# A change to a kernel

A Trainium2 kernel in raw Bass. Each change is traced through the code before it is run; then its result is given, and at the end why.

## The inputs

The reference program's inputs, by name, type and shape:

~~~text
x: float32 [8, 32, 512, 512]
L0_conv_finsler_params: float32 [32, 6]
L1_conv_w_ck: float32 [1, 32]
L1_conv_b_ck: float32 [1]
L1_conv_w_cq: float32 [32, 32]
L1_conv_b_cq: float32 [32]
L1_conv_w_sk: float32 [32, 32]
L1_conv_b_sk: float32 [32]
L1_conv_w_sq: float32 [32, 32]
L1_conv_b_sq: float32 [32]
L1_conv_w_f: float32 [32, 64]
L1_conv_b_f: float32 [32]
~~~

## The kernel

This version passes the check below. Parts that the changes do not touch are left out, as marked.

~~~python
from contextlib import ExitStack
import numpy as np
import concourse.bass as bass
from concourse import mybir
ALU = mybir.AluOpType
ACT = mybir.ActivationFunctionType
F32 = mybir.dt.float32
BF16 = mybir.dt.bfloat16
I32 = mybir.dt.int32
AX_X = mybir.AxisListType.X
RMAX = bass.bass_isa.ReduceOp.max
B, C, H, W = 8, 32, 512, 512
HW = H * W
P = 128
PAIRS = B // 2
R = 5
KS = 2 * R + 1
TAPS = KS * KS - 1
QUARTERS = 4
BANDS = P // (2 * QUARTERS)
TR, TC = H // BANDS, W // QUARTERS
HR, HC = TR + 2 * R, TC + 2 * R
BLK = TR * TC
XLEN = HR * HC + 12
CENTRE = R * HC + R
GC = 16
EPS = 1e-5
NEG = -1e30
ALPHA = 0.65
# ... lines 30 to 38 stand in the diff
OFFS = 24.0
KCAP = 16.5
AT = 4096
# ... lines 42 to 45 left out
BW = 32
MT = AT // BW
QB = TAPS // QUARTERS
CONSTS = 2 + 5 * 4 + 2 * 4 + 3 * 4 + 2
_W = dict(ident=P, same=P, qfold=P, bd=P, img=2, fold=32, sel=8 * P, iota=TAPS, radial=TAPS, offq=QB)
# ... lines 51 to 55 left out
def shape_constants():
# ... lines 57 to 75 left out
    off = (yy + R) * HC + xx + R
# ... lines 77 to 82 left out
def build(nc, x, fp, w_ck, b_ck, w_cq, b_cq, w_sk, b_sk, w_sq, b_sq, w_f, b_f, cst_d, basis_d, tie_d, out):
    x1_d = nc.dram_tensor("x1_scratch", [B, C, H, W], F32, kind="Internal").ap()
    ktab_d = nc.dram_tensor("ktab_scratch", [C, 2 * TAPS], F32, kind="Internal").ap()
    otab_d = nc.dram_tensor("otab_scratch", [C, TAPS], I32, kind="Internal").ap()
    with ExitStack() as ctx:
        def sb(name, shape, dt=F32):
            return ctx.enter_context(nc.sbuf_tensor(name, shape, dt))
        def sem(name):
            return ctx.enter_context(nc.semaphore(name))
        xt = [sb(f"xt{s}", [P, XLEN]) for s in range(2)]
        accf = sb("acc_first", [P, BLK])
        acc = [sb(f"acc{s}", [P, BLK]) for s in range(2)]
        junk = sb("junk", [P, HR // 2 * HC], BF16)
        pst = sb("stat_tile", [P, BLK])
# ... lines 97 to 114 left out
        pacc = sb("pacc", [P, 2, 3])
# ... lines 116 to 118 left out
        px = [sb(f"px{i}", [P, C]) for i in range(2)]
        p1 = [sb(f"p1{i}", [P, C]) for i in range(2)]
        csum = sb("csum", [P, C, 2])
        atab = sb("atab", [P, 8, 8])
        tb = sb("tb", [P, 4, C])
        tb4 = sb("tb4", [P, 4, QUARTERS, C])
        cols = sb("cols", [P, 4, 2])
        st = sb("st", [P, 8, C])
        wf = sb("weights", [P, 9, P])
        wsq, wcq, wf1, wf2, wck, wckp, ipw, wtmp = (wf[:, i, :] for i in range(8))
        wv, wa, wb = (sb(n, [P, P]) for n in ("wv", "wa", "wb"))
        bcol = sb("bcol", [P, 5])
        ones = sb("ones", [P, P])
# ... lines 132 to 144 left out
        pp = sb("pp", [32, BW])
        (W_SUM, W_NORM, W_INV, W_ALPHA, W_IALPHA, W_IDEN, WS_SUM, RM, BIASV, BIASZ, SKSUM, ASUM, ZC, KP, UC,
         REL, GATE, RG, R5, BIASO, TMP, WCOL, WRC, C_EK) = range(24)
        def cc(i):
            return col[:, i:i + 1]
        def const(name):
            return cst[:, CO[name][0]:CO[name][1]]
        ident = const("ident")
        sel = const("sel").rearrange("p (k m) -> p k m", k=8)
        ps_mix = ctx.enter_context(nc.psum_tensor("ps_mix", [P, CH], F32))
        ps_y = ctx.enter_context(nc.psum_tensor("ps_y", [P, CH], F32))
        ps_g = ctx.enter_context(nc.psum_tensor("ps_g", [P, CH], F32))
        ps_col = ctx.enter_context(nc.psum_tensor("ps_col", [P, 512], F32))
        ps_t = ctx.enter_context(nc.psum_tensor("ps_t", [P, 512], F32))
        small = ps_t[:, P:512]
# ... lines 160 to 170 left out
        tap_done = sem("tap_done")
        junk_w = sem("junk_w")
        sums_in = sem("sums_in")
# ... lines 174 to 177 left out
        mix_out = sem("mix_out")
        xs_step = sem("xs_step")
        csum_ready = sem("csum_ready")
# ... lines 181 to 186 stand in the diff
        at_in = [sem(f"at_in{s}") for s in range(2)]
        at_free = [sem(f"at_free{s}") for s in range(2)]
        z_ready = sem("z_ready")
# ... lines 190 to 196 left out
        wj_set = sem("wj_set")
        out_st = [sem(f"out_st{s}") for s in range(2)]
        to_pe = sem("to_pe")
        to_act = sem("to_act")
        to_pool = sem("to_pool")
        pe_small = sem("pe_small")
        act_small = sem("act_small")
        dve_small = sem("dve_small")
# ... lines 205 to 212 stand in the diff
            eng.wait_ge(semaphore, value)
            eng.sem_inc(passed, 1)
        def schedule():
            for g in range(PAIRS + 1):
                for blk in range(4):
                    yield g, blk
        def halo_loads(eng, g, c, s):
            X = xt[s][:, 0:HR * HC].rearrange("p (r c) -> p r c", c=HC)
            img = x.rearrange("b c h w -> c b h w")
            for q in range(QUARTERS):
# ... lines 223 to 226 left out
                src = img[bass.ds(c, 1), 2 * g:2 * g + 2, :, :]
                p0 = 32 * q
                eng.dma_start(X[p0:p0 + 2, R:HR, lo:hi],
                              src[0, :, 0:TR + R, col0:col0 + n]).then_inc(x_in[s], 16)
                for m in range(2):
                    base = src[0, m, TR - R:TR - R + HR, col0:col0 + n]
                    mid = bass.AP(base.tensor, base.offset, [[TR * W, BANDS - 2], [W, HR], [1, n]])
# ... lines 234 to 243 stand in the diff
            base = a[b].rearrange("c h w -> c (h w)")[:, bass.ds(t * AT, AT)]
            return bass.AP(base.tensor, base.offset, [[HW // QUARTERS, QUARTERS], [HW, C], [1, AT]])
        @block.sync
        def _(sp):
            for s in from_one:
                sp.sem_inc(s, 1)
            sp.dma_start(cst[:, :], cst_d).then_inc(const_in, 16)
            sp.dma_start(basis[:, :], basis_d).then_inc(const_in, 16)
            for i, (w, lo) in enumerate(((w_sq, 0), (w_cq, 0), (w_f, 0), (w_f, 32), (w_sk, 0))):
                for q in range(QUARTERS):
                    sp.dma_start(wraw[:, i, 32 * q:32 * q + 32], w[:, lo:lo + 32]).then_inc(const_in, 16)
            with nc.allow_non_contiguous_dma("a few hundred elements, once"):
                for q in range(QUARTERS):
                    sp.dma_start(wckr[:, 32 * q:32 * q + 32], w_ck).then_inc(const_in, 16)
                    sp.dma_start(fpt[:, 32 * q:32 * q + 32], fp.rearrange("c k -> k c")).then_inc(const_in, 16)
                for i, b in enumerate((b_sq, b_cq, b_f)):
                    for q in range(4):
                        sp.dma_start(bcol[32 * q:32 * q + 32, i:i + 1],
                                     b.rearrange("(c a) -> c a", a=1)).then_inc(const_in, 16)
                sp.dma_start(bcol[:, 3:4], bass.AP(b_ck.tensor, b_ck.offset, [[0, P], [1, 1]])).then_inc(const_in, 16)
                sp.dma_start(bcol[0:32, 4:5], b_sk.rearrange("(c a) -> c a", a=1)).then_inc(const_in, 16)
            sp.dma_start(accf[:, 0:QB * TAPS], tie_d).then_inc(tie_in, 16)
# ... lines 266 to 278 stand in the diff
                img, phase = divmod(blk, 2)
                if g > 0 and blk == 0:
                    for s in range(2):
                        sp.wait_ge(x1_st[s], STORES * (C // 2) * g + 1)
                def attention_loads(i, u, g=g, blk=blk, img=img, phase=phase):
                    k = 2 * i + u
                    ls = ((g - 1) * 4 + blk) * 8 + k
                    stored = ((g - 1) * 2 + img) * 8 + (k if phase == 1 else 0)
                    for s in range(2):
                        sp.wait_ge(at_free[s], ls + 1)
                        sp.wait_ge(out_st[s], 16 * stored + 1)
                        sp.dma_start(at[s][:, :], tile_of(x1_d, 2 * (g - 1) + img, 2 * k + s)).then_inc(at_in[s], 16)
                def body(i, u, g=g, blk=blk):
                    if g == PAIRS:
                        attention_loads(i, u)
                        return
                    i2 = 4 * blk + i
                    c = 2 * i2 + u
                    sp.wait_ge(x_free[u], g * (C // 2) + i2 + 1)
                    krs = bass.AP(ktab_d.tensor, 0, [[2 * TAPS, C], [1, 2 * TAPS]])[bass.ds(c, 1), :]
                    sp.dma_start(krow[:, u, :], bass.AP(krs.tensor, krs.offset, [[0, P], [1, 2 * TAPS]])
                                 ).then_inc(row_in[u], 16)
                    sp.dma_start(orow[:, u, :], otab_d[bass.ds(c, 1), :]).then_inc(row_in[u], 16)
                    halo_loads(sp, g, c, u)
# ... lines 303 to 309 stand in the diff
            pool.memset(ones[:, :], 1.0).then_inc(filled, 1)
            pool.memset(xt[0][:, :], NEG).then_inc(filled, 1)
            pool.memset(xt[1][:, :], NEG).then_inc(filled, 1)
            pool.memset(cc(C_EK), -2.0 * OFFS).then_inc(filled, 1)
            to_pool_n = 0
            for g, blk in schedule():
                img, phase = divmod(blk, 2)
# ... lines 317 to 328 stand in the diff
                    if g < PAIRS:
                        own_wait(pool, cur_free[u], g * (C // 2) + i2 + 1)
                        pool.tensor_copy(cur[:, u, :], stat[:, bass.ds(c, 1), :].rearrange("p a k -> p (a k)")
# ... lines 332 to 337 stand in the diff
                        b = 2 * (g - 1) + img
                        if phase == 1:
                            kb = ((g - 1) * 2 + img) * 8 + k
                            own_wait(pool, g_ready, 8 * kb + 1)
                            pool.tensor_copy(selk[:, u, :], sel[:, bass.ds(k, 1), :].rearrange("p a m -> p (a m)")
                                             ).then_inc(selk_set, 1)
                    if g < PAIRS:
                        own_wait(pool, sums_in, n + 1 + 1)
                        pool.tensor_tensor(bnd[:, 0:2], ex[:, u, 0:4:2], ex[:, u, 1:4:2], ALU.add).then_inc(bnd_step, 1)
                        own_wait(pool, bnd_step, 4 * n + 1)
                        pool.tensor_scalar(bnd[:, 2:4], bnd[:, 0:2], 1e-37, 1.01, ALU.add, ALU.mult
                                           ).then_inc(bnd_step, 2)
                        own_wait(pool, bnd_step, 4 * n + 3)
                        pool.tensor_tensor(bnd[:, 0:1], bnd[:, 2:3], bnd[:, 3:4], ALU.mult).then_inc(bnd_step, 1)
                        own_wait(pool, counted, n + 1)
                        pool.partition_all_reduce(cntm[:, :], cntp[:, u:u + 1], P, RMAX).then_inc(cnt_step, 1)
                        own_wait(pool, cnt_step, 2 * n + 1)
                        pool.tensor_copy(cnt[:, u:u + 1], cntm[0:1, :]).then_inc(cnt_step, 1)
                    if g > 0 and phase == 0:
                        ka = ((g - 1) * 2 + img) * 8 + k
# ... lines 358 to 371 stand in the diff
                act_in += 1
                act.wait_ge(to_act, act_in)
                A(out_, in_, fn, **kw).then_inc(act_small, 1)
            act.wait_ge(pe_small, 1)
            A(kk[:, :], small[:, 0:TAPS], ACT.Exp, scale=-E_EXP).then_inc(act_small, 1)
            act.wait_ge(filled, 4)
            act_in += 1
            act.wait_ge(to_act, act_in)
# ... lines 380 to 417 stand in the diff
                    k = 2 * i + u
                    ls = ((g - 1) * 4 + blk) * 8 + k
                    def exp_sum(j, src, scale, bias, col_):
                        act.wait_ge(junk_w, 6 * n + j + 1)
                        ins = A(junk[:, 0:src.shape[1]], src, ACT.Exp, scale=cur[:, u, scale:scale + 1],
                                bias=cur[:, u, bias:bias + 1], accum_out=ex[:, u, col_:col_ + 1])
                        ins.then_inc(junk_w, 1)
                        return ins
                    def y_evac(e):
                        s = e // NCH
                        act.wait_ge(y_ready, 8 * ls + e + 1)
                        if phase == 0:
                            A(ps_y[:, :], ps_y[:, :], ACT.Square, bias=cc(BIASV),
                              accum_out=yacc[:, u, e:e + 1]).then_inc(y_out, 1)
                        else:
                            A(at[s][:, e % NCH * CH:(e % NCH + 1) * CH], ps_y[:, :], ACT.Identity,
                              bias=cc(BIASO)).then_inc(y_out, 1)
                    if g < PAIRS:
                        act.wait_ge(cur_set, n + 1)
                        act.wait_ge(x_in[u], LOADS * (g * (C // 2) + i2 + 1))
# ... lines 438 to 443 stand in the diff
                        act.wait_ge(y_out, 8 * ls + NCH + 1)
# ... lines 445 to 456 stand in the diff
                        act.wait_ge(y_out, 8 * ls + 2 * NCH + 1)
                        act.sem_inc(at_free[1], 1)
                        act.dma_start(tile_of(out, 2 * (g - 1) + img, 2 * k + 1), at[1][:, :]
                                      ).then_inc(out_st[1], 16)
                    if g > 0 and phase == 0:
                        ka = ((g - 1) * 2 + img) * 8 + k
                        act.wait_ge(a_kept, ka + 1)
                        for s in range(2):
                            act.wait_ge(z_ready, 2 * ka + s + 1)
                            A(gates[:, bass.ds((2 * k + s) * MT, MT)], ps_t[:, 0:MT], ACT.Tanh, scale=0.5,
                              bias=cc(BIASZ)).then_inc(z_out, 1)
                            for e in range(NCH * s, NCH * s + NCH):
                                y_evac(e)
# ... lines 470 to 476 stand in the diff
                            A(acc[u][:, e * CH:(e + 1) * CH], ps_mix[:, :], ACT.Identity, bias=cur[:, u, 2:3],
                              accum_out=xacc[:, u, e:e + 1]).then_inc(mix_out, 1)
                        act.wait_ge(mix_out, 4 * n + 4 + 1)
                        act.sem_inc(cur_free[u], 1)
                        dst = x1_d.rearrange("b c h w -> c b h w")[bass.ds(c, 1), 2 * g:2 * g + 2, :, :]
                        for q in range(QUARTERS):
                            for m in range(2):
                                act.dma_start(dst[0, m, :, q * TC:(q + 1) * TC].rearrange("(b r) c -> b r c", r=TR),
                                              acc[u][32 * q + m:32 * q + 32:2, :].rearrange("p (r c) -> p r c", c=TC)
                                              ).then_inc(x1_st[u], 16)
                        A(xacc[:, u, 0:4], xacc[:, u, 0:4],
                          ACT.Identity, scale=-1.0 / BLK, accum_out=xacc[:, u, 5:6]).then_inc(xs_step, 1)
                        act.wait_ge(xs_step, 4 * n + 1 + 1)
                        for j in range(2):
                            act.wait_ge(junk_w, 6 * n + 4 + j + 1)
                            A(junk[:, 0:BLK // 2], acc[u][:, j * BLK // 2:(j + 1) * BLK // 2], ACT.Square,
                              bias=xacc[:, u, 5:6], accum_out=xacc[:, u, j:j + 1]).then_inc(junk_w, 1)
                        act.wait_ge(junk_w, 6 * n + 6 + 1)
                        A(xacc[:, u, 0:2], xacc[:, u, 0:2], ACT.Identity, accum_out=xacc[:, u, 7:8]
                          ).then_inc(xs_step, 1)
                        own_wait(act, xs_step, 4 * n + 2 + 1)
                        for f in range(2):
                            A(p1[f][:, bass.ds(c, 1)], xacc[:, u, 5 + 2 * f:6 + 2 * f], ACT.Identity
                              ).then_inc(xs_step, 1)
                        own_wait(act, csum_ready, n + 1 + 1)
# ... lines 502 to 508 stand in the diff
        def _(pe):
            M = nc.tensor.matmul
# ... lines 511 to 513 left out
            def wait_operands():
                nonlocal ins
                ins += 1
                pe.wait_ge(to_pe, ins)
# ... lines 518 to 521 left out
            M(small[:, 0:TAPS], fpt[:, :], basis[:, :], start=True, stop=True).then_inc(pe_small, 1)
            wait_operands()
            M(small[0:32, 0:2 * TAPS], const("fold"), sums[:, :], start=True, stop=True).then_inc(pe_small, 1)
            for i in range(4):
                wait_operands()
                M(small[:, 0:P], wraw[:, i, :], rep(ident[0:32, 0:32]), start=True, stop=True
                  ).then_inc(pe_small, 1)
            wait_operands()
            M(small[:, 0:P], wckr[:, :], ones[0:1, :], start=True, stop=True).then_inc(pe_small, 1)
            wait_operands()
            M(small[:, 0:1], wck, ones[:, 0:1], start=True, stop=True)
            M(small[:, 1:2], wck, cc(WCOL), start=True, stop=True)
            M(small[0:32, 2:3], wraw[:, 4, 0:32], ones[0:32, 0:1], start=True, stop=True).then_inc(pe_small, 1)
            def stats():
                for _ in range(2):
                    wait_operands()
# ... lines 538 to 576 stand in the diff
                            pe.wait_ge(z_out, 2 * ka + s + 1)
                            pe.wait_ge(at_in[s], 16 * (ls + 1))
                            runs = at[s][:, :].rearrange("p (m j) -> p j m", j=BW)
                            for j in range(BW):
                                last = M(ps_t[:, 0:MT], wj[:, j, :], runs[:, j, :], start=(j == 0), stop=(j == BW - 1))
                            last.then_inc(z_ready, 1)
                            for e in range(NCH * s, NCH * s + NCH):
                                pe.wait_ge(y_out, 8 * ls + e + 1)
                                for h in range(2):
                                    lo = e % NCH * CH + 512 * h
                                    last = M(ps_y[:, 512 * h:512 * h + 512], wv[:, :], at[s][:, lo:lo + 512],
                                             start=True, stop=True)
                                last.then_inc(y_ready, 1)
                    if g > 0 and phase == 1:
                        kb = ((g - 1) * 2 + img) * 8 + k
                        def spread(e):
                            q = e // 2
                            pe.wait_ge(gx_ready, 8 * kb + e + 1)
                            for h in range(2):
                                lo = e % 2 * CH + 512 * h
                                last = M(ps_g[:, 512 * h:512 * h + 512], selk[32 * q:32 * q + 32, u, :],
                                         gates[32 * q:32 * q + 32, lo:lo + 512], start=True, stop=True)
                            last.then_inc(g_ready, 1)
                        pe.wait_ge(selk_set, kb + 1)
                        spread(0)
                        for e in range(2 * NCH):
# ... lines 603 to 608 left out
                            for h in range(2):
# ... lines 610 to 612 left out
                                last = M(yh, wb[:, :], gx[:, e % 2, 512 * h:512 * h + 512], start=False, stop=True)
                            last.then_inc(y_ready, 1)
                    if g < PAIRS:
                        pe.wait_ge(diag_set, n + 1)
                        pe.wait_ge(tap_done, TAPS * (n + 1) + 1)
                        X = xt[u][:, 0:HR * HC].rearrange("p (r c) -> p r c", c=HC)
                        for e in range(NCH):
                            pe.wait_ge(mix_out, 4 * n + e + 1)
                            for h in range(2):
                                r0 = (e * CH + 512 * h) // TC
                                mh = ps_mix[:, 512 * h:512 * h + 512]
                                M(mh, ident, X[:, R + r0:R + r0 + 512 // TC, R:R + TC], start=True, stop=False)
                                last = M(mh, diag[:, u, :], acc[u][:, r0 * TC:r0 * TC + 512], start=False, stop=True)
                            last.then_inc(mix_ready, 1)
                        pe.wait_ge(mix_ready, 4 * n + 4)
                        pe.sem_inc(x_free[u], 1)
                        pe.wait_ge(csum_out, n + 1)
                        pe.wait_ge(mix_out, 4 * n + 4 + 1)
                        for r in range(TR):
# ... lines 632 to 638 stand in the diff
            links = 0
            pe_n = 0
            act_n = 0
            def link(i):
                nonlocal links
# ... lines 644 to 646 left out
            def from_pe():
                nonlocal pe_n
                pe_n += 1
                dve.wait_ge(pe_small, pe_n)
# ... lines 651 to 695 left out
            dve.sem_inc(to_act, 1)
# ... lines 697 to 711 left out
            dve.sem_inc(to_act, 1)
# ... lines 713 to 723 left out
            def stats(nmean, sq):
                ts(st[:, 0, :], nmean[:, :], -float(BLK), None, ALU.mult)
                dve.sem_inc(to_pe, 1)
                from_pe()
                link(V.tensor_copy(st[:, 2, :], small[:, 0:C]))
                def grouped(out_, in_, scale, bias):
                    pair = in_.rearrange("p (g a) -> p g a", a=2)
                    tt(st[:, 5, 0:GC], pair[:, :, 0], pair[:, :, 1], ALU.add)
                    ts(out_.rearrange("p (g a) -> p g a", a=2), st[:, 5, 0:GC].unsqueeze(2).to_broadcast([P, GC, 2]),
                       scale, bias, ALU.mult, ALU.add)
                grouped(st[:, 1, :], st[:, 2, :], 0.5 / HW, 0.0)
                stt(st[:, 3, :], nmean[:, :], 1.0, st[:, 1, :], ALU.mult, ALU.add)
                stt(st[:, 4, :], st[:, 3, :], float(BLK), st[:, 3, :], ALU.mult, ALU.mult)
                tt(st[:, 0, :], st[:, 4, :], sq[:, :], ALU.add)
                dve.sem_inc(to_pe, 1)
                from_pe()
                link(V.tensor_copy(st[:, 7, :], small[:, 0:C]))
                grouped(st[:, 4, :], st[:, 7, :], 0.5 / HW, EPS)
                dve.sem_inc(to_act, 1)
                from_act()
                link(V.reciprocal(st[:, 6, :], st[:, 5, :]))
                tt(st[:, 6, :], st[:, 6, :], st[:, 4, :], ALU.mult)
                tt(st[:, 3, :], st[:, 6, :], st[:, 5, :], ALU.add)
                ts(st[:, 3, :], st[:, 3, :], 0.5, None, ALU.mult)
                link(V.reciprocal(st[:, 6, :], st[:, 3, :]))
            def prepare_pair():
# ... lines 750 to 759 left out
                dve.sem_inc(to_act, 1)
            def prepare_attention():
                stats(p1[0], p1[1])
                link(V.tensor_copy(tb[:, 0, :], st[:, 1, :]))
                link(V.tensor_copy(tb[:, 1, :], st[:, 6, :]))
                stt(st[:, 4, :], st[:, 1, :], -float(HW), st[:, 2, :], ALU.mult, ALU.add)
                tt(tb[:, 3, :], st[:, 4, :], st[:, 6, :], ALU.mult)
                tt(st[:, 4, :], st[:, 7, :], st[:, 6, :], ALU.mult)
                tt(tb[:, 2, :], st[:, 4, :], st[:, 6, :], ALU.mult)
                for q in range(QUARTERS):
                    link(V.tensor_copy(tb4[:, :, q, :], tb[:, :, :]))
                dve.sem_inc(to_pe, 1)
                from_pe()
                link(V.tensor_copy(cols[:, :, :].rearrange("p a b -> p (a b)"), small[:, 0:8]))
                link(V.tensor_copy(classes[:, :, :].rearrange("p a b -> p (a b)"), small[0:32, 32:96]))
            def prepare_gates(img):
                m, r = cols[:, 0, img:img + 1], cols[:, 1, img:img + 1]
                ts(wv[:, :], ipw, r, None, ALU.mult)
                tt(cc(RM), r, m, ALU.mult)
                dve.sem_inc(to_pe, 1)
                from_pe()
                ts(cc(BIASV), small[:, 0:1], -1.0, None, ALU.mult)
                tt(cc(BIASZ), bcol[:, 0:1], small[:, 1:2], ALU.subtract)
                ts(cc(TMP), m, float(HW // BW), None, ALU.mult)
                tt(cc(WRC)[0:32], cc(WS_SUM)[0:32], r[0:32], ALU.mult)
                ts(pp[:, :], classes[:, img, :], cc(TMP)[0:32], cc(WRC)[0:32], ALU.subtract, ALU.mult)
                ts(cc(TMP)[0:32], bcol[0:32, 4:5], float(HW // BW), None, ALU.mult)
                ts(pp[:, :], pp[:, :], cc(TMP)[0:32], None, ALU.add)
                dve.sem_inc(to_pe, 1)
                from_pe()
                ts(skb[:, :], small[:, 0:BW], 1.0 / HW, None, ALU.mult)
                link(V.tensor_reduce(cc(SKSUM), skb[:, :], AX_X, ALU.add))
                ts(skr[:, :], skb[:, :], r, None, ALU.mult)
                dve.sem_inc(to_pool, 1)
                ts(cc(BIASZ), cc(BIASZ), cc(SKSUM), 0.5, ALU.mult, ALU.mult)
                dve.sem_inc(to_act, 1)
            def prepare_output(g, img):
                m, r = cols[:, 0, img:img + 1], cols[:, 1, img:img + 1]
                b2, sh = cols[:, 2, img:img + 1], cols[:, 3, img:img + 1]
                dve.wait_ge(a_kept, 8 * (2 * (g - 1) + img + 1) + 1)
                dve.wait_ge(y_out, 8 * (8 * (4 * (g - 1) + 2 * img + 1)) + 1)
                link(V.tensor_reduce(cc(ASUM), atab[:, :, :].rearrange("p a b -> p (a b)"), AX_X, ALU.add))
                dve.sem_inc(to_pe, 1)
                from_pe()
                tt(cc(ZC), small[:, 0:1], b2, ALU.subtract)
                ts(cc(ZC), cc(ZC), 0.5, None, ALU.mult)
                dve.sem_inc(to_pe, 1)
                from_pe()
                tt(cc(KP), small[:, 0:1], cc(W_IDEN), ALU.mult)
                stt(cc(UC), cc(KP), -0.5, cc(ZC), ALU.mult, ALU.add)
                tt(cc(UC), cc(UC), cc(W_IALPHA), ALU.mult)
                stt(cc(UC), sh, bcol[:, 3:4], cc(UC), ALU.mult, ALU.add)
                dve.sem_inc(to_pe, 1)
                from_pe()
                stt(cc(TMP), bcol[:, 3:4], float(HW), small[:, 1:2], ALU.mult, ALU.add)
                tt(cc(TMP), cc(TMP), bcol[:, 1:2], ALU.mult)
                tt(cc(REL), small[:, 0:1], cc(TMP), ALU.add)
                dve.sem_inc(to_act, 1)
                from_act()
                ts(cc(GATE), cc(GATE), -0.5, 0.5, ALU.mult, ALU.add)
                tt(cc(RG), cc(GATE), r, ALU.mult)
                ts(cc(R5), r, 0.5, None, ALU.mult)
                ts(wtmp, wf2, cc(R5), None, ALU.mult)
                stt(wa[:, :], wf1, cc(RG), wtmp, ALU.mult, ALU.add)
                tt(wa[:, :], wa[:, :], ident, ALU.add)
                ts(wb[:, :], wtmp, -1.0, None, ALU.mult)
                dve.sem_inc(to_pe, 1)
                from_pe()
                tt(cc(TMP), bcol[:, 2:3], m, ALU.add)
                tt(cc(BIASO), cc(TMP), small[:, 0:1], ALU.subtract)
# ... lines 830 to 847 stand in the diff
                    ls = ((g - 1) * 4 + blk) * 8 + k
                    kb = ((g - 1) * 2 + img) * 8 + k
                    def gate_chunk(e):
# ... lines 851 to 853 left out
                            dve.wait_ge(y_ready, 8 * ls + e - 1)
                        dve.wait_ge(g_ready, 8 * kb + e + 1 + 1)
                        V.scalar_tensor_tensor(gx[:, e % 2, :], at[e // NCH][:, e % NCH * CH:(e % NCH + 1) * CH],
# ... lines 857 to 862 stand in the diff
                        return
                    def shifted(off):
                        return xt[u][:, bass.ds(off, TR * HC)].rearrange("p (r c) -> p r c", c=HC)[:, :, 0:TC]
                    def block_of(a):
                        return a[:, :].rearrange("p (r c) -> p r c", c=TC)
                    def offsets(t0, count):
                        return nc.values_load_multi_w_load_instructions(
                            orow[0:1, u, bass.ds(t0, count)], engines=[mybir.EngineType.DVE], min_val=0,
                            max_val=2 * R * HC + 2 * R,
                            skip_runtime_bounds_check_because="a permutation of the table of offsets")[1]
                    dve.wait_ge(row_in[u], 32 * (g * (C // 2) + i2 + 1))
# ... lines 874 to 893 stand in the diff
                            dve.wait_ge(bnd_step, 4 * n + 4)
                            V.tensor_scalar(flag[:, :], krow[:, u, TAPS:2 * TAPS], bnd[:, 0:1], 0.0, ALU.is_lt, ALU.add,
                                            accum_out=cntp[:, u:u + 1]).then_inc(counted, 1)
                    own_wait(dve, cnt_step, 2 * n + 2)
                    need = dve.value_load(cnt[0:1, u:u + 1], min_val=0, max_val=TAPS)
                    def tap_groups(lo, hi):
                        with dve.Fori(lo, hi) as grp:
                            t0 = FIXED + grp * GRP
                            with dve.If(t0 < need):
                                off = offsets(t0, GRP)
                                for j in range(GRP):
                                    def tap(j=j):
                                        dve.wait_ge(tap_done, TAPS * n + t0 + j + 1)
                                        V.scalar_tensor_tensor(
                                            block_of(acc[u]), shifted(off[j]), pen[:, u, bass.ds(t0 + j, 1)],
                                            block_of(acc[u]), ALU.subtract, ALU.max).then_inc(tap_done, 1)
# ... lines 910 to 914 left out
                                    with dve.Else():
                                        dve.sem_inc(tap_done, 1)
                            with dve.Else():
                                dve.sem_inc(tap_done, GRP)
                    tap_groups(0, NEAR)
                    with dve.If(FIXED + NEAR * GRP < need):
# ... lines 921 to 927 stand in the diff
    import concourse.bacc as _bacc
    from concourse.bass_utils import run_bass_kernel_spmd as _run
# ... lines 930 to 935 left out
    args.append(nc.dram_tensor("out_0", (B, C, H, W), F32, kind="ExternalOutput").ap())
# ... lines 937 to 939 left out
~~~

## The check

Each version is built for the chip and then run in the instruction-level simulator with its race detector on. The run must end, and the outputs must be finite and agree with the reference within bounds. A version can fail by a data race, a semaphore race, a deadlock, NaN or inf, wrong values, a read of memory that it has not written, or a refusal by the build. The simulator fills memory that was never written with NaN and refuses most reads of bytes that still belong to an earlier tile.

## Change 1, to the kernel above

~~~diff
--- before.py
+++ after.py
@@ -30,9 +30,9 @@
 E_EXP = 2.0 * ALPHA / (2.0 * ALPHA - 1.0)
 NU = (2.0 * ALPHA - 1.0) * (2.0 * ALPHA) ** (-E_EXP)
 FIRST = 8
-FIXED = 12
+FIXED = 16
 COUNT_AT = 9
-GRP = 9
+GRP = 8
 NEAR = 5
 GROUPS = (TAPS - FIXED) // GRP
 BETA = 8.0
@@ -181,6 +181,9 @@
         csum_out = sem("csum_out")
         acc_free = [sem(f"acc_free{s}") for s in range(2)]
         x1_st = [sem(f"x1_st{s}") for s in range(2)]
+        pre = (pst, acc[0])
+        pre_in = [sem(f"pre_in{s}") for s in range(2)]
+        pre_free = [sem(f"pre_free{s}") for s in range(2)]
         pst_in = sem("pst_in")
         pst_free = sem("pst_free")
         ps_step = sem("ps_step")
@@ -205,8 +208,11 @@
         passed = sem("passed")
         tabs_small = sem("tabs_small")
         block = ctx.enter_context(nc.Block())
-        def loop(eng, count, body):
-            with eng.Fori(0, count // 2) as i:
+        def loop(eng, count, body, hook=None):
+            if hook is not None:
+                body(0, 0, hook)
+                body(0, 1)
+            with eng.Fori(0 if hook is None else 1, count // 2) as i:
                 for u in range(2):
                     body(i, u)
         def own_wait(eng, semaphore, value):
@@ -234,10 +240,10 @@
                     eng.dma_start(X[p0 + 2 + m:p0 + 30:2, :, lo:hi], mid).then_inc(x_in[s], 16)
                 eng.dma_start(X[p0 + 30:p0 + 32, 0:TR + R, lo:hi],
                               src[0, :, H - TR - R:H, col0:col0 + n]).then_inc(x_in[s], 16)
-        def stat_load(eng, g, c):
+        def stat_load(eng, g, c, dst, landed):
             base = x.rearrange("b c h w -> c b (h w)")[bass.ds(c, 1), 2 * g:2 * g + 2, 0:BLK]
             src = bass.AP(base.tensor, base.offset, [[BLK, HW // BLK], [C * HW, 2], [1, BLK]])
-            eng.dma_start(pst[:, :], src).then_inc(pst_in, 16)
+            eng.dma_start(dst[:, :], src).then_inc(landed, 16)
         from_one = (tap_done, sums_in, csum_out, csum_ready, xs_step, junk_w, mix_out, y_out, z_out, gx_ready, a_kept,
                     g_ready, x1_st[0], x1_st[1], out_st[0], out_st[1])
         def tile_of(a, b, t):
@@ -266,13 +272,10 @@
             sp.wait_ge(tabs_small, 2)
             sp.dma_start(ktab_d, krow_o[:, :]).then_inc(tabs_out, 16)
             sp.dma_start(otab_d, orow_o[:, :]).then_inc(tabs_out, 16)
-            def stat_step(g):
-                def body(i2, u):
-                    n = g * C + 2 * i2 + u
-                    sp.wait_ge(pst_free, n + 1)
-                    stat_load(sp, g, 2 * i2 + u)
-                return body
-            loop(sp, C, stat_step(0))
+            def first_stat(i, u):
+                sp.wait_ge(pre_free[u], i + 1)
+                stat_load(sp, 0, 2 * i + u, pre[u], pre_in[u])
+            loop(sp, C, first_stat)
             sp.wait_ge(tabs_out, 32)
             sp.wait_ge(filled, 4)
             for g, blk in schedule():
@@ -303,7 +306,8 @@
                     if g > 0:
                         attention_loads(i, u)
                     if g + 1 < PAIRS:
-                        stat_step(g + 1)(i2, u)
+                        sp.wait_ge(pst_free, g * C + 2 * i2 + u + 1)
+                        stat_load(sp, g + 1, 2 * i2 + u, pst, pst_in)
                 loop(sp, 8, body)
         @block.gpsimd
         def _(pool):
@@ -317,12 +321,13 @@
                 if blk == 0 and g < PAIRS:
                     to_pool_n += 1
                     pool.wait_ge(to_pool, to_pool_n)
-                if g > 0 and phase == 0:
+                def keys():
+                    nonlocal to_pool_n
                     to_pool_n += 1
                     pool.wait_ge(to_pool, to_pool_n)
                     pool.tensor_tensor(wj[:, :, :], wsq.unsqueeze(1).to_broadcast([P, BW, P]),
                                        skr[:, :].unsqueeze(2).to_broadcast([P, BW, P]), ALU.mult).then_inc(wj_set, 1)
-                def body(i, u, g=g, blk=blk, img=img, phase=phase):
+                def body(i, u, hook=None, g=g, blk=blk, img=img, phase=phase):
                     i2 = 4 * blk + i
                     n = g * C + 2 * i2 + u
                     c = 2 * i2 + u
@@ -332,6 +337,8 @@
                                          ).then_inc(cur_set, 1)
                         own_wait(pool, cur_set, n + 1)
                         pool.tensor_scalar(diag[:, u, :], ident, cur[:, u, 1:2], None, ALU.mult).then_inc(diag_set, 1)
+                    if hook:
+                        hook()
                     if g > 0:
                         k = 2 * i + u
                         ls = ((g - 1) * 4 + blk) * 8 + k
@@ -358,14 +365,15 @@
                         own_wait(pool, y_out, 8 * ls + 8 + 1)
                         pool.tensor_copy(atab[:, bass.ds(k, 1), :].rearrange("p a k -> p (a k)"), yacc[:, u, :]
                                          ).then_inc(a_kept, 1)
-                loop(pool, 8, body)
+                loop(pool, 8, body, keys if g > 0 and phase == 0 else None)
         @block.scalar
         def _(act):
             A = nc.scalar.activation
             for s in range(2):
                 act.sem_inc(cur_free[s], 1)
                 act.sem_inc(acc_free[s], 1)
-            act.sem_inc(pst_free, 1)
+            for s in range(2):
+                act.sem_inc(pre_free[s], 1)
             act_in = 0
             def small_fn(out_, in_, fn, **kw):
                 nonlocal act_in
@@ -380,38 +388,36 @@
             A(krow_o[:, TAPS:2 * TAPS], krow_o[:, TAPS:2 * TAPS], ACT.Exp, scale=BETA,
               bias=col[0:32, C_EK:C_EK + 1]).then_inc(tabs_small, 1)
             small_fn(cc(W_NORM), cc(W_NORM), ACT.Sqrt)
-            def stat_tile(g):
-                def body(i2, u):
-                    n = g * C + 2 * i2 + u
-                    act.wait_ge(pst_in, 16 * n + 16)
-                    A(pst[:, :], pst[:, :], ACT.Identity, scale=-1.0 / BLK, accum_out=pacc[:, u, 1:2]
-                      ).then_inc(ps_step, 1)
-                    act.wait_ge(ps_step, 3 * n + 1)
-                    A(pst[:, :], pst[:, :], ACT.Square, scale=-float(BLK), bias=pacc[:, u, 1:2],
-                      accum_out=pacc[:, u, 2:3]).then_inc(ps_step, 1)
-                    own_wait(act, ps_step, 3 * n + 2)
-                    act.sem_inc(pst_free, 1)
-                    for f in range(2):
-                        last = A(px[f][:, bass.ds(2 * i2 + u, 1)], pacc[:, u, f + 1:f + 2], ACT.Identity)
-                    last.then_inc(ps_step, 1)
-                return body
-            loop(act, C, stat_tile(0))
+            def stat_tile(n, c, u, buf, landed, loads, freed):
+                act.wait_ge(landed, 16 * loads)
+                A(buf[:, :], buf[:, :], ACT.Identity, scale=-1.0 / BLK, accum_out=pacc[:, u, 1:2]
+                  ).then_inc(ps_step, 1)
+                act.wait_ge(ps_step, 3 * n + 1)
+                A(buf[:, :], buf[:, :], ACT.Square, scale=-float(BLK), bias=pacc[:, u, 1:2],
+                  accum_out=pacc[:, u, 2:3]).then_inc(ps_step, 1)
+                own_wait(act, ps_step, 3 * n + 2)
+                act.sem_inc(freed, 1)
+                for f in range(2):
+                    last = A(px[f][:, bass.ds(c, 1)], pacc[:, u, f + 1:f + 2], ACT.Identity)
+                last.then_inc(ps_step, 1)
+            loop(act, C, lambda i, u: stat_tile(2 * i + u, 2 * i + u, u, pre[u], pre_in[u], i + 1, pre_free[u]))
+            act.wait_ge(ps_step, 3 * C)
+            act.sem_inc(pst_free, 1)
             for g, blk in schedule():
                 img, phase = divmod(blk, 2)
-                if blk == 0 and g > 0:
-                    small_fn(st[:, 5, :], st[:, 4, :], ACT.Sqrt)
                 if blk == 0 and g < PAIRS:
                     small_fn(st[:, 5, :], st[:, 4, :], ACT.Sqrt)
                     act_in += 1
                     act.wait_ge(to_act, act_in)
-                if g > 0 and phase == 0:
+                def prepare(blk=blk, phase=phase):
+                    nonlocal act_in
+                    if blk == 0:
+                        small_fn(st[:, 5, :], st[:, 4, :], ACT.Sqrt)
+                    if phase == 1:
+                        small_fn(cc(GATE), cc(REL), ACT.Tanh, scale=0.5)
                     act_in += 1
                     act.wait_ge(to_act, act_in)
-                if g > 0 and phase == 1:
-                    small_fn(cc(GATE), cc(REL), ACT.Tanh, scale=0.5)
-                    act_in += 1
-                    act.wait_ge(to_act, act_in)
-                def body(i, u, g=g, blk=blk, img=img, phase=phase):
+                def body(i, u, hook=None, g=g, blk=blk, img=img, phase=phase):
                     i2 = 4 * blk + i
                     n = g * C + 2 * i2 + u
                     c = 2 * i2 + u
@@ -438,6 +444,14 @@
                         half = HR // 2 * HC
                         exp_sum(0, xt[u][:, 0:half], 3, 4, 0)
                         exp_sum(1, xt[u][:, half:2 * half], 3, 4, 1)
+                    if g < PAIRS:
+                        act.wait_ge(tap_done, TAPS * n + FIRST + 1)
+                        exp_sum(2, accf[:, 0:BLK // 2], 5, 6, 2)
+                        exp_sum(3, accf[:, BLK // 2:BLK], 5, 6, 3)
+                        act.wait_ge(junk_w, 6 * n + 4 + 1)
+                        act.sem_inc(sums_in, 1)
+                    if hook:
+                        hook()
                     if g > 0 and phase == 1:
                         for e in range(NCH):
                             y_evac(e)
@@ -445,12 +459,6 @@
                         act.sem_inc(at_free[0], 1)
                         act.dma_start(tile_of(out, 2 * (g - 1) + img, 2 * k + 0), at[0][:, :]
                                       ).then_inc(out_st[0], 16)
-                    if g < PAIRS:
-                        act.wait_ge(tap_done, TAPS * n + FIRST + 1)
-                        exp_sum(2, accf[:, 0:BLK // 2], 5, 6, 2)
-                        exp_sum(3, accf[:, BLK // 2:BLK], 5, 6, 3)
-                        act.wait_ge(junk_w, 6 * n + 4 + 1)
-                        act.sem_inc(sums_in, 1)
                     if g > 0 and phase == 1:
                         for e in range(NCH, 2 * NCH):
                             y_evac(e)
@@ -470,7 +478,7 @@
                             act.wait_ge(y_out, 8 * ls + 4 * s + 4 + 1)
                             act.sem_inc(at_free[s], 1)
                     if g < PAIRS - 1:
-                        stat_tile(g + 1)(i2, u)
+                        stat_tile(n + C, c, u, pst, pst_in, n + 1, pst_free)
                     if g < PAIRS:
                         for e in range(NCH):
                             act.wait_ge(mix_ready, 4 * n + e + 1)
@@ -502,7 +510,7 @@
                         A(csum[:, bass.ds(c, 1), :].rearrange("p a k -> p (a k)"), ps_col[:, 0:2], ACT.Identity
                           ).then_inc(csum_out, 1)
                         act.sem_inc(acc_free[u], 1)
-                loop(act, 8, body)
+                loop(act, 8, body, prepare if g > 0 else None)
             for s in range(2):
                 act.wait_ge(out_st[s], 16 * 8 * B + 1)
         @block.tensor
@@ -538,39 +546,42 @@
                     M(small[:, 0:C], const("same"), st[:, 0, :], start=True, stop=True).then_inc(pe_small, 1)
             for g, blk in schedule():
                 img, phase = divmod(blk, 2)
-                if blk == 0 and g > 0:
-                    stats()
-                    wait_operands()
-                    for f in range(4):
-                        last = M(small[:, 2 * f:2 * f + 2], tb4[:, f, :, :].rearrange("p q c -> p (q c)"), ident[:, 0:2], start=True, stop=True)
-                    for m in range(2):
-                        last = M(small[0:32, 32 * m + 32:32 * m + 64], csum[:, :, m], const("fold"), start=True, stop=True)
-                    last.then_inc(pe_small, 1)
                 if blk == 0 and g < PAIRS:
                     stats()
-                if g > 0 and phase == 0:
-                    wait_operands()
-                    M(small[:, 0:1], wv[:, :], cols[:, 0, img:img + 1], start=True, stop=True)
-                    M(small[:, 1:2], wsq, cc(RM), start=True, stop=True).then_inc(pe_small, 1)
-                    wait_operands()
-                    M(small[:, 0:BW], ones[0:32, :], pp[:, :], start=True, stop=True).then_inc(pe_small, 1)
-                    pe.wait_ge(wj_set, 2 * (g - 1) + img + 1)
-                if g > 0 and phase == 1:
-                    wait_operands()
-                    M(small[:, 0:1], const("qfold"), cc(ASUM), start=True, stop=True).then_inc(pe_small, 1)
-                    wait_operands()
-                    M(small[:, 0:1], wckp, cc(ZC), start=True, stop=True).then_inc(pe_small, 1)
-                    wait_operands()
-                    M(small[:, 0:1], wcq, cc(UC), start=True, stop=True)
-                    M(small[:, 1:2], wck, cols[:, 3, img:img + 1], start=True, stop=True).then_inc(pe_small, 1)
-                    wait_operands()
-                    M(small[:, 0:1], wa[:, :], cols[:, 0, img:img + 1], start=True, stop=True
-                      ).then_inc(pe_small, 1)
-                def body(i, u, g=g, blk=blk, img=img, phase=phase):
+                def prepare(blk=blk, img=img, phase=phase):
+                    if blk == 0:
+                        stats()
+                        wait_operands()
+                        for f in range(4):
+                            last = M(small[:, 2 * f:2 * f + 2], tb4[:, f, :, :].rearrange("p q c -> p (q c)"), ident[:, 0:2], start=True, stop=True)
+                        for m in range(2):
+                            last = M(small[0:32, 32 * m + 32:32 * m + 64], csum[:, :, m], const("fold"), start=True, stop=True)
+                        last.then_inc(pe_small, 1)
+                    if phase == 0:
+                        wait_operands()
+                        M(small[:, 0:1], wv[:, :], cols[:, 0, img:img + 1], start=True, stop=True)
+                        M(small[:, 1:2], wsq, cc(RM), start=True, stop=True).then_inc(pe_small, 1)
+                        wait_operands()
+                        M(small[:, 0:BW], ones[0:32, :], pp[:, :], start=True, stop=True).then_inc(pe_small, 1)
+                        pe.wait_ge(wj_set, 2 * (g - 1) + img + 1)
+                    if phase == 1:
+                        wait_operands()
+                        M(small[:, 0:1], const("qfold"), cc(ASUM), start=True, stop=True).then_inc(pe_small, 1)
+                        wait_operands()
+                        M(small[:, 0:1], wckp, cc(ZC), start=True, stop=True).then_inc(pe_small, 1)
+                        wait_operands()
+                        M(small[:, 0:1], wcq, cc(UC), start=True, stop=True)
+                        M(small[:, 1:2], wck, cols[:, 3, img:img + 1], start=True, stop=True).then_inc(pe_small, 1)
+                        wait_operands()
+                        M(small[:, 0:1], wa[:, :], cols[:, 0, img:img + 1], start=True, stop=True
+                          ).then_inc(pe_small, 1)
+                def body(i, u, hook=None, g=g, blk=blk, img=img, phase=phase):
                     i2 = 4 * blk + i
                     n = g * C + 2 * i2 + u
                     k = 2 * i + u
                     ls = ((g - 1) * 4 + blk) * 8 + k
+                    if hook:
+                        hook()
                     if g > 0 and phase == 0:
                         ka = ((g - 1) * 2 + img) * 8 + k
                         for s in range(2):
@@ -632,7 +643,7 @@
                             last = M(ps_col[:, 0:2], acc[u][:, r * TC:(r + 1) * TC], const("img"),
                                      start=(r == 0), stop=(r == TR - 1))
                         last.then_inc(csum_ready, 1)
-                loop(pe, 8, body)
+                loop(pe, 8, body, prepare if g > 0 else None)
         @block.vector
         def _(dve):
             V = nc.vector
@@ -830,18 +841,19 @@
                 dve.sem_inc(to_act, 1)
             for g, blk in schedule():
                 img, phase = divmod(blk, 2)
-                if blk == 0 and g > 0:
-                    dve.wait_ge(xs_step, 4 * g * C + 1)
-                    dve.wait_ge(csum_out, g * C + 1)
-                    prepare_attention()
                 if blk == 0 and g < PAIRS:
                     dve.wait_ge(ps_step, 3 * (g + 1) * C)
                     prepare_pair()
-                if g > 0 and phase == 0:
-                    prepare_gates(img)
-                if g > 0 and phase == 1:
-                    prepare_output(g, img)
-                def body(i, u, g=g, blk=blk, img=img, phase=phase):
+                def prepare(g=g, blk=blk, img=img, phase=phase):
+                    if blk == 0:
+                        dve.wait_ge(xs_step, 4 * g * C + 1)
+                        dve.wait_ge(csum_out, g * C + 1)
+                        prepare_attention()
+                    if phase == 0:
+                        prepare_gates(img)
+                    else:
+                        prepare_output(g, img)
+                def body(i, u, hook=None, g=g, blk=blk, img=img, phase=phase):
                     i2 = 4 * blk + i
                     n = g * C + 2 * i2 + u
                     k = 2 * i + u
@@ -857,6 +869,8 @@
                                                cols[:, 0, img:img + 1], ps_g[:, :], ALU.subtract, ALU.mult
                                                ).then_inc(gx_ready, 1)
                     if g == PAIRS:
+                        if hook:
+                            hook()
                         if phase == 1:
                             for e in range(2 * NCH):
                                 gate_chunk(e)
@@ -874,20 +888,23 @@
                     dve.wait_ge(cur_set, n + 1)
                     V.tensor_scalar(pen[:, u, :], krow[:, u, 0:TAPS], cur[:, u, 0:1], None, ALU.mult
                                     ).then_inc(pen_set, 1)
-                    off = offsets(0, FIXED)
+                    off = offsets(0, FIRST)
                     dve.wait_ge(x_in[u], LOADS * (g * (C // 2) + i2 + 1))
                     dve.wait_ge(sums_in, n + 1)
                     for t in range(FIXED):
                         if t == FIRST:
                             dve.wait_ge(x1_st[u], STORES * (g * (C // 2) + i2) + 1)
                             dve.wait_ge(acc_free[u], g * (C // 2) + i2 + 1)
-                        before = CENTRE if t == 0 else None
+                        if t == FIRST // 2:
+                            off += offsets(FIRST, FIXED - FIRST)
                         in1 = shifted(CENTRE) if t == 0 else block_of(accf if t <= FIRST else acc[u])
                         if t == 0:
                             dve.wait_ge(pen_set, n + 1)
                         dve.wait_ge(tap_done, TAPS * n + t + 1)
                         V.scalar_tensor_tensor(block_of(accf if t < FIRST else acc[u]), shifted(off[t]),
                                                pen[:, u, t:t + 1], in1, ALU.subtract, ALU.max).then_inc(tap_done, 1)
+                        if hook and t == FIRST - 1:
+                            hook()
                         if g > 0 and phase == 1 and t >= FIXED - 2 * NCH:
                             gate_chunk(t - (FIXED - 2 * NCH))
                         if t == COUNT_AT:
@@ -921,7 +938,7 @@
                         tap_groups(NEAR, GROUPS)
                     with dve.Else():
                         dve.sem_inc(tap_done, (GROUPS - NEAR) * GRP)
-                loop(dve, 8, body)
+                loop(dve, 8, body, prepare if g > 0 else None)
 _INS = ["x", "L0_conv_finsler_params", "L1_conv_w_ck", "L1_conv_b_ck", "L1_conv_w_cq", "L1_conv_b_cq", "L1_conv_w_sk",
         "L1_conv_b_sk", "L1_conv_w_sq", "L1_conv_b_sq", "L1_conv_w_f", "L1_conv_b_f"]
 def kernel(**inputs):
~~~

### Trace

1. Hunks, in order.
   - Constants: FIXED 12→16, GRP 9→8.
   - New semaphores `pre_in`, `pre_free` (two each) and `pre = (pst, acc[0])`.
   - `loop` gains `hook` and peels trip 0.
   - `stat_load` takes a destination and a semaphore.
   - SP: `first_stat` replaces `stat_step(0)`, and later stat loads go into `pst`.
   - Pool: `keys` becomes a hook after `diag`.
   - ACT: `stat_tile` is parametrised, the small functions become a hook, and exp sums 2 and 3 move before the first `y_evac`.
   - PE: the small matmuls become a hook at body start.
   - DVE: `prepare_pair` comes first, the rest is hooked after t=7, offsets load in two parts, and the gate chunks move.

2. Tap counts. TAPS = 11·11−1 = 120. GROUPS = (120−16)/8 = 13. Fixed taps give 16 increments, `tap_groups(0, NEAR)` 5·8 = 40, and the far part or its Else (13−5)·8 = 64. The sum is 120, so `TAPS * n + t + 1` stays aligned for every n. More fixed taps only apply a max that the bound would have allowed to be skipped.

3. Gate chunks. BLK = 32·128 = 4096 and the y counters step 8 per body, so NCH = 4 and chunks run at t = 8..15, all after the hook at t = 7. They read `cols`, and PE reads `wa` and `wb` after its own hook.

4. Offsets. Eight come first; `off += offsets(FIRST, FIXED - FIRST)` runs at t = 4 and yields 8 more. Live then are off[4..7] plus 8 new ones, 12 in all, as many as the old single load. Is `orow[u]` still intact at t = 4? SP overwrites it only after `x_free[u]`, which PE raises after `tap_done` reaches all 120 taps of this body. Intact. The removed `before` has no reader in the printed body.

5. First statistics.
   - Tile 0 uses `pst`, tile 1 `acc[0]`; both are [128, 4096] fp32.
   - `pre_free[u]` starts at 1. SP waits for i+1, and ACT raises it after `own_wait(act, ps_step, 3 * n + 2)`, when Square has finished. For i=0, u=1: load at 1, `pre_in[1]` at 16, free at 2. For i=15 the wait is 16, and 15 frees plus the initial 1 supply it.
   - One load per semaphore is in flight, so the 16s cannot mix.
   - `pacc[:, u]` is rewritten by tile n+2. ACT passed `ps_step` ≥ 3(n+1)+1 before that, which covers the copies of tile n.

6. Could set-up code still use `acc[0]`? Those lines are left out. SP's `wait_ge(tabs_small, 2)` stands ahead of `loop(sp, C, first_stat)`, so table construction has finished before the first write. The first later writer shown is tap 8 of n=0, behind `dve.wait_ge(ps_step, 3 * (g + 1) * C)` = 96, when all 32 tiles are done.

7. Handover to `pst`. ACT waits `ps_step` ≥ 96, then raises `pst_free` to 1. SP's first body load waits for 0+0+1 = 1 and ACT waits `pst_in` ≥ 16(n+1) = 16. For n=95 (g=2, last) these are 96 and 1536. ACT's `ps_step` wait is 3(n+C)+1 = 97 for n=0, after 96. Exact.

8. Loop peeling. `body(0, 0, hook)`, `body(0, 1)`, then Fori(1, 4) gives bodies 0,1 and 2..7. Pool, ACT, PE and DVE have `hook` as third parameter. SP, `first_stat` and the lambda are called without one. Integer indices reach `bass.ds` with a plain number, as `offsets(0, ...)` already did. `nonlocal` finds `to_pool_n` and `act_in` in the enclosing engine functions.

9. Handshake order at g>0, blk 0. DVE runs the pair, then attention, then gates. PE runs `stats()`, then in the hook `stats()`, tb4, gates. ACT runs Sqrt and a wait, then in the hook Sqrt and a wait. Pool waits for the pair, then `keys`. The orders agree. In phase 1, ACT's Tanh answers the signal after REL and the last wait takes the final one.

10. What did the moved attention waits protect in `prepare_pair`? They stood before it at g>0. `px` is covered by `ps_step`. `stat` is read by Pool, and DVE passed `cur_set` for the last channel of g−1. `st` is recomputed by `stats`. ACT's last read of `ps_t` lies in blk 2 and `prepare_output` of blk 3 waited on `y_out` and `a_kept` past it. Part of `prepare_pair` is left out and is not judged.

11. Does new pair work overwrite attention inputs? ACT writes `p1` column 0 and `csum` at the end of its body, after its hook. That hook ends on a signal DVE sends after `prepare_gates`. Both inputs were consumed by then.

12. Cycle check, g=1, blk 0, n=32.
   - DVE taps 0..7 need `x_in`, `row_in`, `cur_set` and `sums_in` only. Pool sets `cur` before its hook.
   - ACT waits `tap_done` for FIRST, and tap 7 is issued before DVE's hook. ACT then raises `sums_in` and enters its hook.
   - PE sits in its hook from the start and its predecessors need only earlier bodies. Pool's `keys` gets `to_pool`, then `wj_set` frees PE.
   - DVE at t=9 waits `bnd_step` 4n+4; Pool reaches it after `keys`.
   No ring forms.

13. Phase 1 (blk 1). Chunk 0 at t=8 needs spread(0), which needs `selk_set`, set by Pool before its bound work. Chunk 2 needs `y_ready` 8ls+1, the first y matmul, and chunk 3 needs 8ls+2, which involves ACT's evacuation of e=0. ACT does this after the exp sums and the hook, and neither needs a later chunk. Lines 603–608 are left out. SP's loads wait only on `at_free` and `pst_free` from earlier bodies.

14. Reused weights. `wa` and `wb` are rewritten in blk 3 while PE read them in blk 1. `prepare_output` waits `y_out` ≥ 8·8·(4(g−1)+2·img+1)+1, which is past blk 1. The same wait covers BIASO and, for the next gates, `wv` and BIASV. `skr` and `wj` are covered by `a_kept`.

15. PSUM bank of `ps_t`. It holds z in columns 0..127 and `small` above them. A PE write beside a DVE read in one bank × quadrant raises an error, by the Trainium skill's PSUM page. DVE's last `small` read (skb) precedes `to_pool`, hence `wj_set`, hence the first z matmul. In blk 1, PE writes `small` only after DVE saw `a_kept`, later than ACT's last Tanh. The bank is safe.

16. g = PAIRS. ACT skips the exp sums, each engine runs the hook in its first body, and DVE waits `xs_step` ≥ 513 and `csum_out` ≥ 129, both reached. Four extra semaphores and no new SBUF.

17. No fault is found. The riskiest new access is the load into `acc[0]`, closed before by `tabs_small` and after by the `ps_step` wait of 96. Next come the hooks inside the first body, closed by tap 7 being issued ahead of DVE's hook. The remaining doubt lies in unseen lines. A pass is expected.

Verdict before the run: it passes the check (chance of passing: 82 in 100).

### Result

The version passed the check.

## Why change 1 passed

A near version failed with a data race:

~~~text
RaceCondition: Single-core race (core 0)
WRITE(stat_tile) without proper synchronization with prior op WRITE(stat_tile) that updates pre_in0 to 256, but this WRITE only waited on pre_in0 >= 240. Both are SDMA packets (numbered per (queue, engine) ring, over the whole run, in the order their producers registered them): prior is packets on HWDGE queue of SP (qSPDynamicHW) engines 0,1,2,3,4,5,6,7,8,9,10,11,12,13,14,15 (#77 on engine 0); current is packets on HWDGE queue of SP (qSPDynamicHW) engines 0,1,2,3,4,5,6,7,8,9,10,11,12,13,14,15 (#97 on engine 0): same ring (engine 0), but no packet from #77 up to (not including) #97 carries DMB  [cut]
[cut]
~~~

From that version to this one:

~~~diff
--- before.py
+++ after.py
@@ -373,5 +373,4 @@
                 act.sem_inc(cur_free[s], 1)
                 act.sem_inc(acc_free[s], 1)
-            act.sem_inc(pst_free, 1)
             for s in range(2):
                 act.sem_inc(pre_free[s], 1)
@@ -403,4 +402,6 @@
                 last.then_inc(ps_step, 1)
             loop(act, C, lambda i, u: stat_tile(2 * i + u, 2 * i + u, u, pre[u], pre_in[u], i + 1, pre_free[u]))
+            act.wait_ge(ps_step, 3 * C)
+            act.sem_inc(pst_free, 1)
             for g, blk in schedule():
                 img, phase = divmod(blk, 2)
~~~

The riskiest place is the handover of `pst`. In the prologue `pre = (pst, acc[0])` sends channels 0, 2, ..., 30 into `pst` on `pre_in[0]`; the bodies then load the next pair into the same tile on `pst_in`. SP's sixteenth prologue load waits `pre_free[0]` ≥ 16, so SP knows only that fifteen loads, `pre_in0` = 15·16 = 240, have landed. The first body load waits only `pst_free` ≥ 1.

In the passing version that 1 comes after `act.wait_ge(ps_step, 3 * C)` = 96. ACT reaches 96 only after waiting `pre_in[0]` ≥ 256 and finishing both passes over the tile.

The near version raised `pst_free` at ACT's start and lacked this wait. Its message matches: the prior write brings `pre_in0` to 256, while the new write had waited only for 240. The new write is likely the first body load, since the text is cut. Both ran on SP's HWDGE queue.

The message reports that the same ring gives no order here, and the Trainium skill's DMA page agrees: a write after an earlier write is not ordered by the ring, so SP must know the first load complete before it issues the second, here through ACT's wait on that load's completion semaphore and then `pst_free`. ACT's in-place passes over the tile would have been exposed too (not run).

On a chip. No chip run of this version is shown, and a pass in the simulator leaves that open.

The trace in hindsight. The forecast was right. Step 7 decided it, with `pst_free`, the 96 and the first wait of 1, though it did not say what an early 1 would allow; step 17 then called `acc[0]` the riskiest access, while the near run failed on `pst`.

Step 12, "need `x_in`, `row_in`, `cur_set` and `sums_in` only": `pen_set` and `tap_done` are also waited for, both raised by DVE itself. Step 13, "wait only on `at_free` and `pst_free`": SP also waits on `x_free[u]` and `out_st[s]`, and on `x1_st` at a new group. Neither changes the verdict.

Step 6 rests partly on unseen set-up, and steps 10 and 13 on left-out lines. The pass settles these for the simulator only.

To carry over. When a prologue and a main loop load the same buffer under different semaphores, check that the main loop's first free credit is given only after the prologue's last load has landed and been consumed. Being on the same DMA queue does not order the two loads.
